# A change to a kernel

A Trainium2 kernel in raw Bass. Each change is traced through the code before it is run; then its result is given, and at the end why.

## The inputs

From the reference program:

~~~python
kernel_name = 'mk_adj_preln_d1_adj_r2_bc9330'
_drawn_inputs = setup_inputs
def setup_inputs(seed: int=0):
    np.random.seed(seed)
    _w = jnp.asarray
    def _rec_inputs():
        import jax
        import jax.numpy as jnp
        _gk = jax.random.key(seed)
        x = -0.0002928 + 1 * jax.random.normal(jax.random.fold_in(_gk, 1), (64, 128, 256), jnp.float32)
        _a = jax.random.bernoulli(jax.random.fold_in(_gk, 2), 0.125, (64, 128, 128))
        adj = _a.astype(jnp.int32)
        return (x, adj)
    x, adj = _rec_inputs()
    def _L0_gnn_setup():
        import jax, jax.numpy as jnp
        import numpy as np
        L = 3
        D = 256
        B, N = (8, 512)
        EPS = 1e-05
        def layernorm(x, gamma, beta):
            mu = jnp.mean(x, axis=-1, keepdims=True)
            var = jnp.var(x, axis=-1, keepdims=True)
            return (x - mu) * jax.lax.rsqrt(var + EPS) * gamma + beta
        key = jax.random.key(seed)
        ks = jax.random.split(key, 12)
        s = 1.0 / np.sqrt(D)
        node_features = jax.random.normal(ks[0], (B, N, D), dtype=jnp.float32)
        adjacency_matrix = jax.random.randint(ks[1], (B, N, N), 0, 2, dtype=jnp.int32)
        return {'node_features': node_features, 'adjacency_matrix': adjacency_matrix, 'attn_w': jax.random.normal(ks[2], (L, 2 * D), dtype=jnp.float32) * (1.0 / np.sqrt(2 * D)), 'attn_b': jax.random.normal(ks[3], (L,), dtype=jnp.float32) * 0.01, 'W1': jax.random.normal(ks[4], (L, D, 4 * D), dtype=jnp.float32) * s, 'b1': jnp.zeros((L, 4 * D), dtype=jnp.float32), 'W2': jax.random.normal(ks[5], (L, 4 * D, D), dtype=jnp.float32) * (1.0 / np.sqrt(4 * D)), 'b2': jnp.zeros((L, D), dtype=jnp.float32), 'g1': jnp.ones((L, D), dtype=jnp.float32), 'beta1': jnp.zeros((L, D), dtype=jnp.float32), 'g2': jnp.ones((L, D), dtype=jnp.float32), 'beta2': jnp.zeros((L, D), dtype=jnp.float32)}
    _L0_gnn_all = _L0_gnn_setup()
    _L0_gnn_in = {k: v for k, v in _L0_gnn_all.items() if k in ('attn_w', 'attn_b', 'W1', 'b1', 'W2', 'b2', 'g1', 'beta1', 'g2', 'beta2')}
    del _L0_gnn_all
    return {'x': x, 'adj': adj, 'L0_gnn_attn_w': _L0_gnn_in['attn_w'], 'L0_gnn_attn_b': _L0_gnn_in['attn_b'], 'L0_gnn_W1': _L0_gnn_in['W1'], 'L0_gnn_b1': _L0_gnn_in['b1'], 'L0_gnn_W2': _L0_gnn_in['W2'], 'L0_gnn_b2': _L0_gnn_in['b2'], 'L0_gnn_g1': _L0_gnn_in['g1'], 'L0_gnn_beta1': _L0_gnn_in['beta1'], 'L0_gnn_g2': _L0_gnn_in['g2'], 'L0_gnn_beta2': _L0_gnn_in['beta2']}
def setup_inputs(seed=0):
    import zlib
    import numpy as np
    out = dict(_drawn_inputs(seed))
    spreads = {'L0_gnn_b1': (0.0, 0.1),
     'L0_gnn_b2': (0.0, 0.1),
     'L0_gnn_g1': (1.0, 0.2),
     'L0_gnn_beta1': (0.0, 0.1),
     'L0_gnn_g2': (1.0, 0.2),
     'L0_gnn_beta2': (0.0, 0.1)}
    factors = {'L0_gnn_attn_b': 64.0}
    for name, (base, spread) in spreads.items():
        noise = np.random.default_rng([zlib.crc32(name.encode()), seed]).standard_normal(out[name].shape)
        drawn = base * np.exp(spread * noise) if base else spread * noise
        out[name] = jnp.asarray(drawn.astype(out[name].dtype))
    for name, factor in factors.items():
        out[name] = (out[name] * factor).astype(out[name].dtype)
    return out
~~~

## The kernel

This version passes the check below. Parts that the changes do not touch are left out, as marked.

~~~python
from contextlib import ExitStack
import concourse.bass as bass
from concourse import mybir
from concourse.alu_op_type import AluOpType as ALU
ACT = mybir.ActivationFunctionType
AX_X = mybir.AxisListType.X
F32 = mybir.dt.float32
F32R = mybir.dt.float32r
BF16 = mybir.dt.bfloat16
I32 = mybir.dt.int32
P = 128
GPI = 4
TOK = GPI * P
EPS = 1e-5
SLOPE = 0.2
BIG = 3.0e38
LAG = 2
def gnn_kernel(nc, x, adj, attn_w, attn_b, W1, b1, W2, b2, g1, beta1, g2, beta2, out):
    B, N, D = x.shape
    L, _, HID = W1.shape
    assert N == P and D % P == 0 and HID % P == 0 and B % GPI == 0
    ITEMS = B // GPI
    KD = D // P
    KH = HID // P
    BANKS = GPI * D // 512
    PER = GPI // BANKS
    STEPS = L * ITEMS
    assert KH % 4 == 0 and ITEMS % 2 == 0 and BANKS == 2 and KD == 2 and GPI * P == 512
    with ExitStack() as ctx:
        def sb(name, shape, dt=F32):
            return ctx.enter_context(nc.sbuf_tensor(name, shape, dt))
        def ps(name, shape):
            return ctx.enter_context(nc.psum_tensor(name, shape, F32))
        def sem(name):
            return ctx.enter_context(nc.semaphore(name))
        xs = sb("xs", [P, ITEMS, GPI, D])
        masked = sb("masked", [P, ITEMS, GPI, P], BF16)
        sij = sb("sij", [P, ITEMS, 2 * GPI])
        W1hi = sb("W1hi", [P, KD, HID], F32R)
        W1lo = sb("W1lo", [P, KD, HID], F32R)
        W2hi = sb("W2hi", [P, KH, D], F32R)
        W2lo = sb("W2lo", [P, KH, D], F32R)
        W1raw = sb("W1raw", [P, KD, HID])
        W2raw = sb("W2raw", [P, KH, D])
        aw = sb("aw", [P, L, 2, D])
# ... lines 46 to 59 stand in the diff
        eT = sb("eT", [P, GPI, P])
        tmax = sb("tmax", [P, GPI])
        negm = sb("negm", [P, GPI])
        den = sb("den", [P, GPI])
# ... lines 64 to 98 stand in the diff
        in_bn = sem("in_bn")
        in_mv = sem("in_mv")
        in_rs = sem("in_rs")
        in_nmr = sem("in_nmr")
# ... lines 103 to 109 stand in the diff
        t_ready = sem("t_ready")
        max_steps = sem("max_steps")
        exp_done = sem("exp_done")
        et_ready = sem("et_ready")
        et_copied = sem("et_copied")
        rden_ready = sem("rden_ready")
        agg_ready = sem("agg_ready")
        r_done = sem("r_done")
        bn1 = sem("bn1")
        mv1_done = sem("mv1_done")
# ... lines 120 to 127 stand in the diff
        w2_done = sem("w2_done")
        bn2 = sem("bn2")
        mv2_done = sem("mv2_done")
        f_free = sem("f_free")
        rs2_steps = sem("rs2_steps")
        x_done = sem("x_done")
        o_ready = sem("o_ready")
# ... lines 135 to 146 stand in the diff
                    body(l, 2 * j + head, 1)
                    body(l, 2 * j + head + 1, 0)
                for i in range(tail, ITEMS):
                    body(l, i, i % 2)
        def at(l, i, off):
            n = l * ITEMS + i + off
            if isinstance(n, int) and not 0 <= n < STEPS:
                return None
            return n
        def group(l, i, off):
            if isinstance(i, int):
                return (i + off) % ITEMS
# ... lines 159 to 212 stand in the diff
            nc.gpsimd.memset(ident[:, :], 0.0).then_inc(s_id, 1)
            nc.gpsimd.memset(mhalf[:, :], -0.5).then_inc(s_id, 1)
            nc.gpsimd.memset(epsc[:, :], EPS).then_inc(s_id, 1)
            pool.wait_ge(s_id, 3)
            nc.gpsimd.affine_select(out=ident[:, :], in_=ident[:, :], compare_op=ALU.not_equal, fill=1.0,
                                    base=0, pattern=[[-1, P]], channel_multiplier=1).then_inc(s_id, 1)
            def rstd(n, mv, mv_done, ve, rs, steps_sem):
                pool.wait_ge(mv_done, GPI * (n + 1))
                nc.gpsimd.tensor_tensor(ve[:, :], mv[:, :, 1], epsc[:, :], ALU.add).then_inc(steps_sem, 1)
                pool.wait_ge(steps_sem, 2 * n + 1)
                nc.gpsimd.tensor_tensor(rs[:, :], ve[:, :], mhalf[:, :], ALU.pow).then_inc(steps_sem, 1)
            def split_w1(l, c):
                cols = slice(c * P, (c + 1) * P)
                if l:
                    pool.wait_ge(u_ready, KH * (ITEMS * l - 1) + c + 1)
                nc.gpsimd.tensor_copy(W1hi[:, :, cols], W1raw[:, :, cols]).then_inc(w_hi, 1)
                pool.wait_ge(w_hi, 2 * (KH * l + c) + 1)
                nc.gpsimd.tensor_tensor(W1lo[:, :, cols], W1raw[:, :, cols], W1hi[:, :, cols].bitcast(F32),
                                        ALU.subtract).then_inc(w1_ready, 1)
            def split_w2(l, c):
                if l:
                    pool.wait_ge(w2_done, KH * (ITEMS * l - 1) + c + 1)
                nc.gpsimd.tensor_copy(W2hi[:, c, :], W2raw[:, c, :]).then_inc(w_hi, 1)
                pool.wait_ge(w_hi, 2 * (KH * l + c) + 2)
                nc.gpsimd.tensor_tensor(W2lo[:, c, :], W2raw[:, c, :], W2hi[:, c, :].bitcast(F32),
                                        ALU.subtract).then_inc(w2_ready, 1)
            def split_layer(l):
                pool.wait_ge(s_w1raw, 16 * (l + 1))
                pool.wait_ge(s_w2raw, 16 * (l + 1))
# ... lines 242 to 284 stand in the diff
                after(act, rden_ready, n)
                for q in range(GPI):
                    nc.scalar.activation(e[:, q, :], t[:, q, :], ACT.Exp, bias=negm[:, q:q + 1],
                                         accum_out=den[:, q:q + 1]).then_inc(exp_done, 1)
            def copy_eT(n):
# ... lines 290 to 301 stand in the diff
                after(act, glo_ready, m - 1)
                nc.scalar.activation(G[:, c % 2, :], U[:, c % 2, :], ACT.Gelu, bias=b1c[:, l, c:c + 1]).then_inc(gelu_done, 1)
# ... lines 304 to 320 stand in the diff
        @block.vector
# ... lines 322 to 383 stand in the diff
                dve.wait_ge(sjb_ready, n + 1)
                after(dve, exp_done, GPI * n)
                for q in range(GPI):
                    nc.vector.scalar_tensor_tensor(
                        out=t[:, q, :], in0=T[:, 0, q * P:(q + 1) * P], scalar=ssc[:, p, q:q + 1],
                        in1=masked[:, g, q, :], op0=ALU.add, op1=ALU.add).then_inc(t_ready, 1)
                dve.wait_ge(t_ready, GPI * (n + 1))
                nc.vector.scalar_tensor_tensor(out=t[:, :, :], in0=t[:, :, :], scalar=SLOPE, in1=t[:, :, :],
                                               op0=ALU.mult, op1=ALU.max).then_inc(max_steps, 1)
                dve.wait_ge(max_steps, 3 * n + 1)
                nc.vector.tensor_reduce(tmax[:, :], t[:, :, :], AX_X, ALU.max).then_inc(max_steps, 1)
                dve.wait_ge(max_steps, 3 * n + 2)
                nc.vector.tensor_scalar(negm[:, :], tmax[:, :], -1.0, None, ALU.mult).then_inc(max_steps, 1)
            def reciprocal(n):
                dve.wait_ge(exp_done, GPI * (n + 1))
                nc.vector.reciprocal(rden[:, :], den[:, :]).then_inc(rden_ready, 1)
            def residual(n, g):
                dve.wait_ge(rden_ready, n + 1)
                after(dve, ht_psum, KD * n)
                for q in range(GPI):
                    dve.wait_ge(agg_ready, BANKS * n + q // PER + 1)
                    nc.vector.scalar_tensor_tensor(
                        out=r[:, q, :], in0=T[:, q // PER, (q % PER) * D:(q % PER + 1) * D],
                        scalar=rden[:, q:q + 1], in1=xs[:, g, q, :], op0=ALU.mult, op1=ALU.add).then_inc(r_done, 1)
            def statistics1(n):
                for q in range(GPI):
                    dve.wait_ge(r_done, GPI * n + q + 1)
                    nc.vector.bn_stats(st1[:, q, :], r[:, q, :]).then_inc(bn1, 1)
            def aggregate1(n):
                for q in range(GPI):
                    nc.vector.bn_aggr(mv1[:, q, :], st1[:, q, :]).then_inc(mv1_done, 1)
            def normalise1(n):
                dve.wait_ge(rs1_steps, 2 * n + 2)
                for q in range(GPI):
                    nc.vector.tensor_scalar(r[:, q, :], r[:, q, :], mv1[:, q, 0:1], rs1[:, q:q + 1],
                                            ALU.subtract, ALU.mult).then_inc(n1_done, 1)
# ... lines 420 to 431 stand in the diff
                after(dve, w2_done, m - 3)
                nc.vector.tensor_tensor(Glo[c % 4][:, :], G[:, c % 2, :], Ghi[c % 4][:, :].bitcast(F32),
                                        ALU.subtract).then_inc(glo_ready, 1)
            def f_of(p, q):
                return F[:, p, q // PER, (q % PER) * D:(q % PER + 1) * D]
            def statistics2(n, p):
                dve.wait_ge(w2_done, KH * (n + 1))
                for q in range(GPI):
                    nc.vector.bn_stats(st2[:, q, :], f_of(p, q)).then_inc(bn2, 1)
            def aggregate2(n):
                for q in range(GPI):
                    nc.vector.bn_aggr(mv2[:, q, :], st2[:, q, :]).then_inc(mv2_done, 1)
            def centre2(n, g, p, l):
                for q in range(GPI):
                    dve.wait_ge(mv2_done, GPI * n + q + 1)
                    nc.vector.scalar_tensor_tensor(out=xs[:, g, q, :], in0=f_of(p, q), scalar=mv2[:, q, 0:1],
                                                   in1=g2r[:, l, :], op0=ALU.subtract, op1=ALU.mult).then_inc(f_free, 1)
            def finish2(n, g, l):
                dve.wait_ge(rs2_steps, 2 * n + 2)
                for q in range(GPI):
# ... lines 452 to 509 stand in the diff
            dve.wait_ge(bn2, GPI * STEPS)
            aggregate2(last)
            centre2(last, ITEMS - 1, last % 2, L - 1)
            finish2(last, ITEMS - 1, L - 1)
        @block.tensor
# ... lines 515 to 528 stand in the diff
            def aggregate(n, g):
                pe.wait_ge(et_copied, n + 1)
                pe.wait_ge(t_ready, GPI * (n + 1))
                for q in range(GPI):
                    last = nc.tensor.matmul(T[:, q // PER, (q % PER) * D:(q % PER + 1) * D], eT[:, q, :],
                                            xs[:, g, q, :], start=True, stop=True, skip_group_check=True)
                    if q % PER == PER - 1:
                        last.then_inc(agg_ready, 1)
            def transpose_h(n):
                pe.wait_ge(n1_done, GPI * (n + 1))
                for k in range(KD):
                    for q in range(GPI):
                        last = nc.tensor.transpose(T[:, k, q * P:(q + 1) * P], r[:, q, k * P:(k + 1) * P], ident[:, :])
                    last.then_inc(ht_psum, 1)
            def w1(n, p, l, c, first):
                m = KH * n + c
# ... lines 545 to 551 stand in the diff
                for at_, (w, h, k) in enumerate(pairs):
                    last = nc.tensor.matmul(U[:, c % 2, :], w[:, k, cols], h[:, k, :],
                                            start=(at_ == 0), stop=(at_ == len(pairs) - 1))
# ... lines 555 to 571 stand in the diff
                    pe.wait_ge(w2_ready, KH * l + c + 1)
                pe.wait_ge(gelu_done, 2 * m + 2)
                pe.wait_ge(glo_ready, m + 1)
                for q in range(GPI):
                    toks = slice(q * P, (q + 1) * P)
                    dst = F[:, p, q // PER, (q % PER) * D:(q % PER + 1) * D]
                    for g, w in ((Ghi[c % 4], W2hi), (Ghi[c % 4], W2lo), (Glo[c % 4], W2hi)):
                        last = nc.tensor.matmul(dst, g[:, toks], w[:, c, :], start=False, stop=(c == KH - 1),
# ... lines 580 to 586 stand in the diff
            transpose_h(0)
            sj_rows(1, 1)
            def body(l, i, p):
                n, nxt, far, prev = at(l, i, 0), at(l, i, 1), at(l, i, 2), at(l, i, -1)
                first = isinstance(i, int) and i == 0
                for c in range(KH):
                    w1(n, p, l, c, first)
                    if c < LAG:
                        if prev is not None:
# ... lines 596 to 611 stand in the diff
                w2(STEPS - 1, (STEPS - 1) % 2, L - 1, c, False)
_INS = ['x', 'adj', 'L0_gnn_attn_w', 'L0_gnn_attn_b', 'L0_gnn_W1', 'L0_gnn_b1', 'L0_gnn_W2', 'L0_gnn_b2',
        'L0_gnn_g1', 'L0_gnn_beta1', 'L0_gnn_g2', 'L0_gnn_beta2']
_OUTS = [((64, 128, 256), 'float32')]
def kernel(**inputs):
    import numpy as _np
    import concourse.bacc as _bacc
    from concourse import mybir as _mybir
    from concourse.bass_utils import run_bass_kernel_spmd as _run
    nc = _bacc.Bacc("TRN2", target_bir_lowering=False, num_devices=1)
    arrays, args = {}, []
    for name in _INS:
        a = _np.ascontiguousarray(inputs[name])
        arrays[f"in_{name}_dram"] = a
        args.append(nc.dram_tensor(f"in_{name}_dram", a.shape, _mybir.dt.from_np(a.dtype), kind="ExternalInput").ap())
    for i, (shape, dtype) in enumerate(_OUTS):
        dt = _mybir.dt.from_np(_np.dtype(dtype))
# ... lines 629 to 632 left out
~~~

## The check

Each version is built for the chip and then run in the instruction-level simulator with its race detector on. The run must end, and the outputs must be finite and agree with the reference within bounds. A version can fail by a data race, a semaphore race, a deadlock, NaN or inf, wrong values, a read of memory that it has not written, or a refusal by the build. The simulator fills memory that was never written with NaN and refuses most reads of bytes that still belong to an earlier tile.

## Change 1, to the kernel above

~~~diff
--- before.py
+++ after.py
@@ -46,14 +46,13 @@
         ab = sb("ab", [P, L])
         g2r = sb("g2r", [P, L, D])
         be2r = sb("be2r", [P, L, D])
-        b2s = sb("b2s", [P, L, D], F32R)
         b1c = sb("b1c", [P, L, KH])
         g1c = sb("g1c", [P, L, KD])
         be1c = sb("be1c", [P, L, KD])
+        b2c = sb("b2c", [P, L, KD])
         ident = sb("ident", [P, P])
-        identr = sb("identr", [P, P], F32R)
-        ones = sb("ones", [P, P], F32R)
-        xin = sb("xin", [P, 2, GPI, D])
+        xin = sb("xin", [P, GPI, D])
+        adjin = sb("adjin", [P, GPI, P], I32)
         ssc = sb("ssc", [P, 2, 2 * GPI])
         t = sb("t", [P, GPI, P])
         e = sb("e", [P, GPI, P])
@@ -64,35 +63,40 @@
         rden = sb("rden", [P, GPI])
         r = sb("r", [P, GPI, D])
         hT = sb("hT", [P, KD, TOK])
+        hTb = sb("hTb", [P, KD, TOK])
         Hhi = [sb(f"Hhi{b}", [P, KD, TOK], F32R) for b in range(2)]
         Hlo = [sb(f"Hlo{b}", [P, KD, TOK], F32R) for b in range(2)]
         G = sb("G", [P, 2, TOK])
         Ghi = [sb(f"Ghi{b}", [P, TOK], F32R) for b in range(4)]
         Glo = [sb(f"Glo{b}", [P, TOK], F32R) for b in range(4)]
         junk = sb("junk", [P, 2, D], BF16)
+        st0 = sb("st0", [P, GPI, 6])
         st1 = sb("st1", [P, GPI, 6])
         st2 = sb("st2", [P, GPI, 6])
+        mv0 = sb("mv0", [P, GPI, 2])
         mv1 = sb("mv1", [P, GPI, 2])
         mv2 = sb("mv2", [P, GPI, 2])
+        ve0 = sb("ve0", [P, GPI])
         ve1 = sb("ve1", [P, GPI])
         ve2 = sb("ve2", [P, GPI])
+        rs0 = sb("rs0", [P, GPI])
         rs1 = sb("rs1", [P, GPI])
         rs2 = sb("rs2", [P, GPI])
-        nmr = sb("nmr", [P, 2, GPI])
+        nmr = sb("nmr", [P, GPI])
         mhalf = sb("mhalf", [P, GPI])
         epsc = sb("epsc", [P, GPI])
         U = ps("U", [P, 2, 512])
         F = ps("F", [P, 2, BANKS, 512])
         T = ps("T", [P, 2, 512])
         s_const = sem("s_const")
+        s_const2 = sem("s_const2")
         s_w1raw = sem("s_w1raw")
         s_w2raw = sem("s_w2raw")
-        s_xin = [sem(f"s_xin{b}") for b in range(2)]
-        s_adj = [sem(f"s_adj{b}") for b in range(2)]
+        s_xin = sem("s_xin")
+        s_adj = sem("s_adj")
         s_out = sem("s_out")
         s_id = sem("s_id")
-        s_prep = sem("s_prep")
-        s_b2z = sem("s_b2z")
+        s_b2 = sem("s_b2")
         w1_ready = sem("w1_ready")
         w2_ready = sem("w2_ready")
         w_hi = sem("w_hi")
@@ -103,7 +107,9 @@
         x0_done = sem("x0_done")
         mask_done = sem("mask_done")
         mask_ready = sem("mask_ready")
+        dots0_done = sem("dots0_done")
         dots_done = sem("dots_done")
+        s0_ready = sem("s0_ready")
         s_ready = sem("s_ready")
         s_copied = sem("s_copied")
         sjb_ready = sem("sjb_ready")
@@ -120,8 +126,9 @@
         rs1_steps = sem("rs1_steps")
         n1_done = sem("n1_done")
         ht_psum = sem("ht_psum")
-        ht_full = sem("ht_full")
-        h_split = sem("h_split")
+        h_act = sem("h_act")
+        h_lo = sem("h_lo")
+        f_open = sem("f_open")
         u_ready = sem("u_ready")
         gelu_done = sem("gelu_done")
         glo_ready = sem("glo_ready")
@@ -135,12 +142,11 @@
         x_g = x.rearrange("(i q) n d -> i n q d", q=GPI)
         out_g = out.rearrange("(i q) n d -> i n q d", q=GPI)
         adj_g = adj.rearrange("(i q) n m -> i n q m", q=GPI)
-        adjin = [e[:, :, :].bitcast(I32), eT[:, :, :].bitcast(I32)]
-        CONSTS = 9
+        CONSTS = 6
         def steps(engine, body):
             for l in range(L):
                 head = 3 if l == 0 else 1
-                tail = ITEMS - 1 if l < L - 1 else ITEMS - 3
+                tail = ITEMS - 3 if l in (0, L - 1) else ITEMS - 1
                 for i in range(head):
                     body(l, i, i % 2)
                 with engine.Fori(0, (tail - head) // 2) as j:
@@ -159,54 +165,50 @@
             return i + off if off < 2 else (i + off) % ITEMS
         def layer(l, i, off):
             return (l * ITEMS + i + off) // ITEMS if isinstance(i, int) else l
+        def has_features(l, i):
+            return l == 0 and (not isinstance(i, int) or i + 3 < ITEMS)
         def after(engine, semaphore, value):
             if not isinstance(value, int) or value > 0:
                 engine.wait_ge(semaphore, value)
         block = ctx.enter_context(nc.Block())
         @block.sync
         def _(sp):
+            def load(n):
+                if not (isinstance(n, int) and n == 0):
+                    sp.wait_ge(x0_done, GPI * n)
+                    sp.wait_ge(mask_done, n)
+                sp.dma_start(xin[:, :, :], x_g[n, :, :, :]).then_inc(s_xin, 16)
+                sp.dma_start(adjin[:, :, :], adj_g[n, :, :, :]).then_inc(s_adj, 16)
+            load(0)
             sp.dma_start(aw[:, :, :, :].rearrange("p l a d -> p (l a d)"),
                          attn_w.rearrange("l a -> (l a)").partition_broadcast(P)).then_inc(s_const, 16)
             sp.dma_start(ab[:, :], attn_b.partition_broadcast(P)).then_inc(s_const, 16)
-            def load(j, b):
-                if not (isinstance(j, int) and j == 0):
-                    sp.wait_ge(x0_done, GPI * (2 * j + b - 1))
-                    sp.wait_ge(mask_done, 2 * j + b - 1)
-                sp.dma_start(xin[:, b, :, :], x_g[2 * j + b, :, :, :]).then_inc(s_xin[b], 16)
-                sp.dma_start(adjin[b], adj_g[2 * j + b, :, :, :]).then_inc(s_adj[b], 16)
-            load(0, 0)
-            load(0, 1)
+            for dst, src in ((g1c, g1), (be1c, beta1), (b2c, b2), (b1c, b1)):
+                sp.dma_start(dst[:, :, :], src.rearrange("l (k p) -> p l k", p=P),
+                             allow_slow_non_contiguous=True).then_inc(s_const, 16)
+            load(1)
             sp.dma_start(W1raw[:, :, :], W1[0].rearrange("(k p) f -> p k f", p=P)).then_inc(s_w1raw, 16)
             sp.dma_start(W2raw[:, :, :], W2[0].rearrange("(c p) d -> p c d", p=P)).then_inc(s_w2raw, 16)
-            for row in (0, 32):
-                sp.dma_start(r[row:row + 1, 0:L, :], b2.unsqueeze(0)).then_inc(s_const, 16)
-            sp.dma_start(g2r[:, :, :].rearrange("p l d -> p (l d)"),
-                         g2.rearrange("l d -> (l d)").partition_broadcast(P)).then_inc(s_const, 16)
-            sp.dma_start(be2r[:, :, :].rearrange("p l d -> p (l d)"),
-                         beta2.rearrange("l d -> (l d)").partition_broadcast(P)).then_inc(s_const, 16)
-            sp.dma_start(b1c[:, :, :], b1.rearrange("l (c p) -> p l c", p=P), allow_slow_non_contiguous=True).then_inc(s_const, 16)
-            sp.dma_start(g1c[:, :, :], g1.rearrange("l (k p) -> p l k", p=P), allow_slow_non_contiguous=True).then_inc(s_const, 16)
-            sp.dma_start(be1c[:, :, :], beta1.rearrange("l (k p) -> p l k", p=P), allow_slow_non_contiguous=True).then_inc(s_const, 16)
-            with sp.Fori(1, ITEMS // 2) as j:
-                load(j, 0)
-                load(j, 1)
-            for l in range(1, L):
+            for dst, src in ((g2r, g2), (be2r, beta2)):
+                sp.dma_start(dst[:, :, :].rearrange("p l d -> p (l d)"),
+                             src.rearrange("l d -> (l d)").partition_broadcast(P)).then_inc(s_const2, 16)
+            with sp.Fori(2, ITEMS) as n:
+                load(n)
+            def load_weights(l):
                 sp.wait_ge(w1_ready, KH * l)
                 sp.wait_ge(w2_ready, KH * l)
                 sp.dma_start(W1raw[:, :, :], W1[l].rearrange("(k p) f -> p k f", p=P)).then_inc(s_w1raw, 16)
                 sp.dma_start(W2raw[:, :, :], W2[l].rearrange("(c p) d -> p c d", p=P)).then_inc(s_w2raw, 16)
+            for l in range(1, L):
+                load_weights(l)
             sp.wait_ge(x0_done, GPI * ITEMS)
-            for b in range(2):
-                sp.dma_start(xin[:, b, :, :], x_g[b, :, :, :]).then_inc(s_xin[b], 16)
-            def store(j, b):
-                sp.wait_ge(o_ready, 2 * j + b + 1)
-                sp.dma_start(out_g[2 * j + b, :, :, :], xs[:, 2 * j + b, :, :]).then_inc(s_out, 16)
-            with sp.Fori(0, ITEMS // 2 - 1) as j:
-                for b in range(2):
-                    store(j, b)
-                    sp.dma_start(xin[:, b, :, :], x_g[2 * j + b + 2, :, :, :]).then_inc(s_xin[b], 16)
-            store(ITEMS // 2 - 1, 0)
-            store(ITEMS // 2 - 1, 1)
+            sp.dma_start(xin[:, :, :], x_g[0, :, :, :]).then_inc(s_xin, 16)
+            with sp.Fori(0, ITEMS - 1) as g:
+                sp.wait_ge(o_ready, g + 1)
+                sp.dma_start(xin[:, :, :], x_g[g + 1, :, :, :]).then_inc(s_xin, 16)
+                sp.dma_start(out_g[g, :, :, :], xs[:, g, :, :]).then_inc(s_out, 16)
+            sp.wait_ge(o_ready, ITEMS)
+            sp.dma_start(out_g[ITEMS - 1, :, :, :], xs[:, ITEMS - 1, :, :]).then_inc(s_out, 16)
             sp.wait_ge(s_out, 16 * ITEMS)
         @block.gpsimd
         def _(pool):
@@ -242,43 +244,36 @@
                 for c in range(KH):
                     split_w1(l, c)
                     split_w2(l, c)
-            def input_rstd(j, b):
-                if not (isinstance(j, int) and j == 0):
-                    pool.wait_ge(x0_done, GPI * (2 * j + b - 1))
-                rstd(2 * j + b, (mv1, mv2)[b], in_mv, (ve1, ve2)[b], (rs1, rs2)[b], in_rs)
-            input_rstd(0, 0)
-            input_rstd(0, 1)
-            with pool.Fori(1, ITEMS // 2) as j:
-                input_rstd(j, 0)
-                input_rstd(j, 1)
+            rstd(0, mv0, in_mv, ve0, rs0, in_rs)
+            rstd(1, mv0, in_mv, ve0, rs0, in_rs)
             split_layer(0)
+            rstd(2, mv0, in_mv, ve0, rs0, in_rs)
             rstd(0, mv1, mv1_done, ve1, rs1, rs1_steps)
-            def output(n, g, p):
+            def output(n, g):
                 pool.wait_ge(x_done, GPI * (n + 1))
-                pool.wait_ge(s_xin[p], 16 * (ITEMS // 2) + 8 * (g + 2 - p))
-                nc.gpsimd.tensor_tensor(xs[:, g, :, :], xs[:, g, :, :], xin[:, p, :, :], ALU.add).then_inc(o_ready, 1)
+                pool.wait_ge(s_xin, 16 * (ITEMS + g + 1))
+                nc.gpsimd.tensor_tensor(xs[:, g, :, :], xs[:, g, :, :], xin[:, :, :], ALU.add).then_inc(o_ready, 1)
             def body(l, i, p):
+                if has_features(l, i):
+                    rstd(i + 3, mv0, in_mv, ve0, rs0, in_rs)
                 if at(l, i, 1) is not None:
                     rstd(at(l, i, 1), mv1, mv1_done, ve1, rs1, rs1_steps)
                 if at(l, i, -1) is not None:
                     rstd(at(l, i, -1), mv2, mv2_done, ve2, rs2, rs2_steps)
                     if layer(l, i, -1) == L - 1:
-                        output(at(l, i, -1), group(l, i, -1), 1 - p)
+                        output(at(l, i, -1), group(l, i, -1))
                 if isinstance(i, int) and i == ITEMS - 1 and l < L - 1:
                     split_layer(l + 1)
             steps(pool, body)
             rstd(STEPS - 1, mv2, mv2_done, ve2, rs2, rs2_steps)
-            output(STEPS - 1, ITEMS - 1, (STEPS - 1) % 2)
+            output(STEPS - 1, ITEMS - 1)
         @block.scalar
         def _(act):
-            def features(i, b):
-                act.wait_ge(in_nmr, i + 1)
-                for q in range(GPI):
-                    nc.scalar.activation(xs[:, i, q, :], xin[:, b, q, :], ACT.Relu, bias=nmr[:, b, q:q + 1],
-                                         scale=(rs1, rs2)[b][:, q:q + 1]).then_inc(x0_done, 1)
-            with act.Fori(0, ITEMS // 2) as j:
-                features(2 * j, 0)
-                features(2 * j + 1, 1)
+            def features(n):
+                act.wait_ge(in_nmr, n + 1)
+                for q in range(GPI):
+                    nc.scalar.activation(xs[:, n, q, :], xin[:, q, :], ACT.Relu, bias=nmr[:, q:q + 1],
+                                         scale=rs0[:, q:q + 1]).then_inc(x0_done, 1)
             def exps(n):
                 act.wait_ge(max_steps, 3 * (n + 1))
                 after(act, et_ready, n)
@@ -290,12 +285,15 @@
                 act.wait_ge(et_ready, n + 1)
                 after(act, agg_ready, BANKS * n)
                 nc.scalar.copy(eT[:, :, :], T[:, 1, :].rearrange("p (q j) -> p q j", q=GPI)).then_inc(et_copied, 1)
-            def affine_h(n, l):
-                after(act, h_split, 2 * KD * n)
+            def affine_h(n, l, p):
+                after(act, h_lo, KD * n)
+                after(act, u_ready, KH * (n - 1))
+                after(act, f_open, n)
                 for k in range(KD):
                     act.wait_ge(ht_psum, KD * n + k + 1)
-                    nc.scalar.activation(hT[:, k, :], T[:, k, :], ACT.Identity, bias=be1c[:, l, k:k + 1],
-                                         scale=g1c[:, l, k:k + 1]).then_inc(ht_full, 1)
+                    for dst, bias in ((hT, be1c), (Hhi[p], be1c), (hTb, b2c)):
+                        nc.scalar.activation(dst[:, k, :], T[:, k, :], ACT.Identity, bias=bias[:, l, k:k + 1],
+                                             scale=g1c[:, l, k:k + 1]).then_inc(h_act, 1)
             def gelu(n, l, c):
                 m = KH * n + c
                 act.wait_ge(u_ready, m + 1)
@@ -304,17 +302,23 @@
                 after(act, w2_done, m - 3)
                 nc.scalar.activation(Ghi[c % 4][:, :], U[:, c % 2, :], ACT.Gelu, bias=b1c[:, l, c:c + 1]).then_inc(gelu_done, 1)
             act.wait_ge(s_const, 16 * CONSTS)
+            act.wait_ge(s_b2, 1)
+            features(0)
             exps(0)
+            features(1)
             copy_eT(0)
-            affine_h(0, 0)
+            features(2)
             exps(1)
+            affine_h(0, 0, 0)
             def body(l, i, p):
                 for c in range(KH):
                     gelu(at(l, i, 0), l, c)
-                    if c == 0 and at(l, i, 1) is not None:
+                    if c == 1 and at(l, i, 1) is not None:
                         copy_eT(at(l, i, 1))
+                    if c == 4 and has_features(l, i):
+                        features(i + 3)
                     if c == 5 and at(l, i, 1) is not None:
-                        affine_h(at(l, i, 1), layer(l, i, 1))
+                        affine_h(at(l, i, 1), layer(l, i, 1), 1 - p)
                     if c == 7 and at(l, i, 2) is not None:
                         exps(at(l, i, 2))
             steps(act, body)
@@ -322,62 +326,54 @@
         def _(dve):
             dve.wait_ge(s_id, 4)
             dve.wait_ge(s_const, 16 * CONSTS)
-            nc.vector.tensor_copy(identr[:, :], ident[:, :]).then_inc(s_prep, 1)
-            nc.vector.tensor_scalar(ones[:, :], ident[:, :], 0.0, 1.0, ALU.mult, ALU.add).then_inc(s_prep, 1)
-            nc.vector.tensor_scalar(b2s[:, :, :], aw[:, :, 0, :], 0.0, 0.0, ALU.mult, ALU.mult).then_inc(s_prep, 1)
-            dve.wait_ge(s_prep, 3)
-            for row in (0, 32):
-                nc.vector.tensor_copy(b2s[row:row + 1, :, :], r[row:row + 1, 0:L, :]).then_inc(s_prep, 1)
-            dve.wait_ge(s_prep, 5)
-            nc.vector.tensor_tensor(b2s[32:33, :, :], r[32:33, 0:L, :], b2s[32:33, :, :].bitcast(F32),
-                                    ALU.subtract).then_inc(s_prep, 1)
-            def dots(m, g, l):
-                for a in range(2):
-                    for q in range(GPI):
-                        if a * GPI + q >= 2:
-                            dve.wait_ge(dots_done, 2 * GPI * m + a * GPI + q - 1)
-                        nc.vector.scalar_tensor_tensor(
-                            out=junk[:, q % 2, :], in0=xs[:, g, q, :], scalar=1.0, in1=aw[:, l, a, :], op0=ALU.mult,
-                            op1=ALU.mult, accum_out=sij[:, g, a * GPI + q:a * GPI + q + 1]).then_inc(dots_done, 1)
-                dve.wait_ge(dots_done, 2 * GPI * (m + 1))
-                nc.vector.tensor_scalar(sij[:, g, 0:GPI], sij[:, g, 0:GPI], ab[:, l:l + 1], None,
-                                        ALU.add).then_inc(s_ready, 1)
-            def statistics(i, j, b):
-                dve.wait_ge(s_xin[b], 16 * (j + 1))
-                for q in range(GPI):
-                    nc.vector.bn_stats((st1, st2)[b][:, q, :], xin[:, b, q, :]).then_inc(in_bn, 1)
-                dve.wait_ge(s_adj[b], 16 * (j + 1))
-                dve.wait_ge(in_bn, GPI * (i + 1))
+            nc.vector.tensor_tensor(b2c[:, :, :], b2c[:, :, :], be1c[:, :, :], ALU.add).then_inc(s_b2, 1)
+            def dots(m, g, l, a, done, ready):
+                for q in range(GPI):
+                    if a * GPI + q >= 2:
+                        dve.wait_ge(done, 2 * GPI * m + a * GPI + q - 1)
+                    nc.vector.scalar_tensor_tensor(
+                        out=junk[:, q % 2, :], in0=xs[:, g, q, :], scalar=1.0, in1=aw[:, l, a, :], op0=ALU.mult,
+                        op1=ALU.mult, accum_out=sij[:, g, a * GPI + q:a * GPI + q + 1]).then_inc(done, 1)
+                if a == 1:
+                    dve.wait_ge(done, 2 * GPI * (m + 1))
+                    nc.vector.tensor_scalar(sij[:, g, 0:GPI], sij[:, g, 0:GPI], ab[:, l:l + 1], None,
+                                            ALU.add).then_inc(ready, 1)
+            def statistics0(n):
+                dve.wait_ge(s_xin, 16 * (n + 1))
+                for q in range(GPI):
+                    nc.vector.bn_stats(st0[:, q, :], xin[:, q, :]).then_inc(in_bn, 1)
+            def aggregate0(n):
+                for q in range(GPI):
+                    nc.vector.bn_aggr(mv0[:, q, :], st0[:, q, :]).then_inc(in_mv, 1)
+            def minus_mean(n):
+                dve.wait_ge(in_rs, 2 * n + 2)
+                nc.vector.scalar_tensor_tensor(out=nmr[:, :], in0=mv0[:, :, 0], scalar=-1.0, in1=rs0[:, :],
+                                               op0=ALU.mult, op1=ALU.mult).then_inc(in_nmr, 1)
+            def mask(n):
+                dve.wait_ge(s_adj, 16 * (n + 1))
                 nc.vector.scalar_tensor_tensor(
-                    out=masked[:, i, :, :], in0=adjin[b], scalar=-1.0,
+                    out=masked[:, n, :, :], in0=adjin[:, :, :], scalar=-1.0,
                     in1=ident[:, :].unsqueeze(1).broadcast_to([P, GPI, P]), op0=ALU.mult,
                     op1=ALU.is_ge).then_inc(mask_done, 1)
-                for q in range(GPI):
-                    nc.vector.bn_aggr((mv1, mv2)[b][:, q, :], (st1, st2)[b][:, q, :]).then_inc(in_mv, 1)
-            def minus_mean(i, b):
-                dve.wait_ge(mask_done, i + 1)
-                nc.vector.tensor_scalar(masked[:, i, :, :], masked[:, i, :, :], -BIG, None, ALU.mult).then_inc(mask_ready, 1)
-                dve.wait_ge(in_rs, 2 * i + 2)
-                nc.vector.scalar_tensor_tensor(out=nmr[:, b, :], in0=(mv1, mv2)[b][:, :, 0], scalar=-1.0,
-                                               in1=(rs1, rs2)[b][:, :],
-                                               op0=ALU.mult, op1=ALU.mult).then_inc(in_nmr, 1)
-            def input_dots(i):
-                dve.wait_ge(x0_done, GPI * (i + 1))
-                dots(i, i, 0)
-            statistics(0, 0, 0)
-            minus_mean(0, 0)
-            with dve.Fori(0, ITEMS // 2 - 1) as j:
-                for b in range(2):
-                    i = 2 * j + b
-                    statistics(i + 1, j + b, 1 - b)
-                    input_dots(i)
-                    minus_mean(i + 1, 1 - b)
-            statistics(ITEMS - 1, ITEMS // 2 - 1, 1)
-            input_dots(ITEMS - 2)
-            minus_mean(ITEMS - 1, 1)
-            input_dots(ITEMS - 1)
-            def copy_s(n, g, p):
-                dve.wait_ge(s_ready, n + 1)
+            def scale_mask(n):
+                dve.wait_ge(mask_done, n + 1)
+                nc.vector.tensor_scalar(masked[:, n, :, :], masked[:, n, :, :], -BIG, None, ALU.mult).then_inc(mask_ready, 1)
+            def features(n):
+                statistics0(n)
+                dve.wait_ge(in_bn, GPI * (n + 1))
+                aggregate0(n)
+                mask(n)
+                minus_mean(n)
+                scale_mask(n)
+            def first_dots(n, a):
+                if a == 0:
+                    dve.wait_ge(x0_done, GPI * (n + 1))
+                dots(n, n, 0, a, dots0_done, s0_ready)
+            def copy_s(n, g, p, l):
+                if l == 0:
+                    dve.wait_ge(s0_ready, n + 1)
+                else:
+                    dve.wait_ge(s_ready, n - ITEMS + 1)
                 after(dve, t_ready, GPI * (n - 1))
                 nc.vector.tensor_copy(ssc[:, p, :], sij[:, g, :]).then_inc(s_copied, 1)
             def scores(n, g, p):
@@ -420,12 +416,9 @@
             def split_h(n, p):
                 after(dve, u_ready, KH * (n - 1))
                 for k in range(KD):
-                    dve.wait_ge(ht_full, KD * n + k + 1)
-                    nc.vector.tensor_copy(Hhi[p][:, k, :], hT[:, k, :]).then_inc(h_split, 1)
-                for k in range(KD):
-                    dve.wait_ge(h_split, 2 * KD * n + k + 1)
+                    dve.wait_ge(h_act, 3 * (KD * n + k) + 2)
                     nc.vector.tensor_tensor(Hlo[p][:, k, :], hT[:, k, :], Hhi[p][:, k, :].bitcast(F32),
-                                            ALU.subtract).then_inc(h_split, 1)
+                                            ALU.subtract).then_inc(h_lo, 1)
             def split_g(n, c):
                 m = KH * n + c
                 dve.wait_ge(gelu_done, 2 * m + 2)
@@ -452,58 +445,89 @@
                     dve.wait_ge(f_free, GPI * n + q + 1)
                     nc.vector.scalar_tensor_tensor(out=xs[:, g, q, :], in0=xs[:, g, q, :], scalar=rs2[:, q:q + 1],
                                                    in1=be2r[:, l, :], op0=ALU.mult, op1=ALU.add).then_inc(x_done, 1)
-            def next_dots(n, g, l):
+            def next_dots(n, g, l, a):
                 if l + 1 < L:
                     dve.wait_ge(x_done, GPI * (n + 1))
-                    dots(n + ITEMS, g, l + 1)
-            copy_s(0, 0, 0)
+                    dots(n, g, l + 1, a, dots_done, s_ready)
+            features(0)
+            first_dots(0, 0)
+            first_dots(0, 1)
+            copy_s(0, 0, 0, 0)
             scores(0, 0, 0)
+            features(1)
             reciprocal(0)
             residual(0, 0)
             statistics1(0)
             dve.wait_ge(bn1, GPI)
             aggregate1(0)
+            first_dots(1, 0)
+            first_dots(1, 1)
+            copy_s(1, 1, 1, 0)
             normalise1(0)
+            features(2)
             split_h(0, 0)
-            copy_s(1, 1, 1)
             scores(1, 1, 1)
+            dve.wait_ge(s_const2, 16 * 2)
             def body(l, i, p):
                 n, nxt, far, prev = at(l, i, 0), at(l, i, 1), at(l, i, 2), at(l, i, -1)
+                feat = i + 3 if has_features(l, i) else None
+                first_far = l == 0 and (not isinstance(i, int) or i + 2 < ITEMS)
                 for c in range(KH):
+                    if c == 2 and feat is not None:
+                        dve.wait_ge(in_bn, GPI * (feat + 1))
                     if c == 3 and nxt is not None:
                         dve.wait_ge(bn1, GPI * (nxt + 1))
                     if c == 4 and prev is not None:
                         dve.wait_ge(bn2, GPI * (prev + 1))
                     split_g(n, c)
-                    if c == 3 and nxt is not None:
-                        aggregate1(nxt)
-                    if c == 4 and prev is not None:
-                        aggregate2(prev)
-                    if c == 0 and nxt is not None:
-                        reciprocal(nxt)
-                    if c == 1 and nxt is not None:
-                        residual(nxt, group(l, i, 1))
-                    if c == 2 and nxt is not None:
-                        statistics1(nxt)
-                    if c == 3 and prev is not None:
-                        statistics2(prev, 1 - p)
+                    if c == 0:
+                        if nxt is not None:
+                            reciprocal(nxt)
+                        if first_far:
+                            first_dots(far, 0)
+                    if c == 1 and feat is not None:
+                        statistics0(feat)
+                    if c == 2:
+                        if feat is not None:
+                            aggregate0(feat)
+                        if nxt is not None:
+                            residual(nxt, group(l, i, 1))
+                            statistics1(nxt)
+                    if c == 3:
+                        if nxt is not None:
+                            aggregate1(nxt)
+                        if prev is not None:
+                            statistics2(prev, 1 - p)
+                        if feat is not None:
+                            minus_mean(feat)
                     if c == 4:
+                        if prev is not None:
+                            aggregate2(prev)
                         if nxt is not None:
                             normalise1(nxt)
                         if prev is not None:
                             centre2(prev, group(l, i, -1), 1 - p, layer(l, i, -1))
-                    if c == 5 and prev is not None:
-                        finish2(prev, group(l, i, -1), layer(l, i, -1))
+                        if first_far:
+                            first_dots(far, 1)
+                    if c == 5:
+                        if far is not None:
+                            copy_s(far, group(l, i, 2), p, 0 if first_far else 1)
+                        if prev is not None:
+                            finish2(prev, group(l, i, -1), layer(l, i, -1))
+                        if feat is not None:
+                            mask(feat)
                     if c == 6:
                         if nxt is not None:
                             split_h(nxt, 1 - p)
-                        if far is not None:
-                            copy_s(far, group(l, i, 2), p)
+                        if feat is not None:
+                            scale_mask(feat)
+                        if prev is not None:
+                            next_dots(prev, group(l, i, -1), layer(l, i, -1), 0)
                     if c == 7:
-                        if prev is not None:
-                            next_dots(prev, group(l, i, -1), layer(l, i, -1))
                         if far is not None:
                             scores(far, group(l, i, 2), p)
+                        if prev is not None:
+                            next_dots(prev, group(l, i, -1), layer(l, i, -1), 1)
             steps(dve, body)
             last = STEPS - 1
             statistics2(last, last % 2)
@@ -515,14 +539,14 @@
         def _(pe):
             def sj_rows(n, p):
                 pe.wait_ge(s_copied, n + 1)
-                after(pe, ht_full, KD * (n - 1) + 1)
+                after(pe, h_act, 3 * KD * (n - 1) + 3)
                 for q in range(GPI):
                     last = nc.tensor.transpose(T[:, 0, q * P:(q + 1) * P],
                                                ssc[:, p, GPI + q:GPI + q + 1].to_broadcast([P, P]), ident[:, :])
                 last.then_inc(sjb_ready, 1)
             def transpose_e(n):
                 pe.wait_ge(exp_done, GPI * (n + 1))
-                after(pe, ht_full, KD * n)
+                after(pe, h_act, 3 * KD * n)
                 for q in range(GPI):
                     last = nc.tensor.transpose(T[:, 1, q * P:(q + 1) * P], e[:, q, :], ident[:, :])
                 last.then_inc(et_ready, 1)
@@ -545,7 +569,8 @@
                 if first:
                     pe.wait_ge(w1_ready, KH * l + c + 1)
                 if c == 0:
-                    pe.wait_ge(h_split, 2 * KD * (n + 1))
+                    pe.wait_ge(h_act, 3 * KD * (n + 1))
+                    pe.wait_ge(h_lo, KD * (n + 1))
                 after(pe, gelu_done, 2 * (m - 1))
                 cols = slice(c * P, (c + 1) * P)
                 pairs = [(w, h, k) for w, h in ((W1hi, Hhi[p]), (W1hi, Hlo[p]), (W1lo, Hhi[p])) for k in range(KD)]
@@ -555,17 +580,13 @@
                 last.then_inc(u_ready, 1)
             def open_f(n, p):
                 after(pe, f_free, GPI * (n - 1))
-                for bank in range(BANKS):
-                    nc.tensor.matmul(F[:, p, bank, :].rearrange("p (a d) -> p a d", a=PER), ones[:, :],
-                                     b2s[:, layer_of[0], :].unsqueeze(1).broadcast_to([P, PER, D]),
-                                     start=True, stop=False, skip_group_check=True)
                 for q in range(GPI):
                     for k in range(KD):
-                        for h in (Hhi[p], Hlo[p]):
-                            c0 = (q % PER) * D + k * P
-                            nc.tensor.matmul(F[:, p, q // PER, c0:c0 + P], h[:, k, q * P:(q + 1) * P], identr[:, :],
-                                             start=False, stop=False, skip_group_check=True)
-            layer_of = [0]
+                        c0 = (q % PER) * D + k * P
+                        last = nc.tensor.matmul(F[:, p, q // PER, c0:c0 + P], hTb[:, k, q * P:(q + 1) * P], ident[:, :],
+                                                is_transpose=True, start=(q % PER == 0 and k == 0), stop=False,
+                                                skip_group_check=True)
+                last.then_inc(f_open, 1)
             def w2(n, p, l, c, first):
                 m = KH * n + c
                 if first:
@@ -580,7 +601,6 @@
                                                 skip_group_check=True)
                 last.then_inc(w2_done, 1)
             pe.wait_ge(s_id, 4)
-            pe.wait_ge(s_prep, 6)
             sj_rows(0, 0)
             transpose_e(0)
             aggregate(0, 0)
@@ -596,16 +616,15 @@
                             w2(prev, 1 - p, layer(l, i, -1), KH - LAG + c, False)
                     else:
                         if c == LAG:
-                            layer_of[0] = l
                             open_f(n, p)
                         w2(n, p, l, c - LAG, first)
-                    if c == 0 and nxt is not None:
+                    if c == 1 and nxt is not None:
                         transpose_e(nxt)
-                    if c == 1 and nxt is not None:
+                    if c == 2 and nxt is not None:
                         aggregate(nxt, group(l, i, 1))
                     if c == 5 and nxt is not None:
                         transpose_h(nxt)
-                    if c == 7 and far is not None:
+                    if c == 6 and far is not None:
                         sj_rows(far, p)
             steps(pe, body)
             for c in range(KH - LAG, KH):
~~~

### Trace

1. Hunks in order.
- Buffers: b2s, identr and ones go; b2c, adjin, hTb, st0, mv0, ve0 and rs0 come. xin and nmr lose their second slot.
- Semaphores: s_const2, single s_xin and s_adj, s_b2, dots0_done, s0_ready, h_act, h_lo and f_open arrive. s_prep, s_b2z, ht_full and h_split leave.
- CONSTS goes from 9 to 6, the tail in `steps` changes, and `has_features` is new.
- SP: the loads become single slot, and the final x reload goes through s_xin.
- Pool: the input-rstd loop is replaced by `rstd(0..2, mv0, ...)` in the prologue and `rstd(i + 3, mv0, ...)` in the body; `output` uses s_xin.
- ACT: `features(n)` is spread over prologue and body; `affine_h` writes hT, Hhi and hTb.
- DVE: input statistics, mask and dots are interleaved with the main pipeline.
- PE: waits move to h_act and h_lo; `open_f` becomes transposes of hTb into F; the trip positions of transpose_e, aggregate and sj_rows shift.

2. Space. Per partition, b2s frees 3072 bytes, identr and ones 1024, and the second xin slot 4096. Against that adjin takes 2048, hTb 4096, and the small tiles a few hundred. The total shrinks.

3. Constants. The s_const increments are aw, ab and the four of `for dst, src in ((g1c, g1), ...)`, which is 6 × 16 = 96, matching `16 * CONSTS`. g2r and be2r go to s_const2, awaited as 32 by DVE before the body. b2c becomes b2 + beta1 under s_b2, and ACT waits `act.wait_ge(s_b2, 1)` before any use. Every new name has a writer before its reader.

4. Is the single xin slot safe? `load(n)` waits `x0_done >= GPI * n` and `mask_done >= n`. For n = 1 these are 4 and 1: all four Relus of item 0 are done, and so is the mask. The DVE bn_stats reads of item 0 precede, through in_bn, in_mv, in_rs and in_nmr, those Relus. The slot is free when refilled. For the final phase, reload g + 1 waits `o_ready >= g + 1`, and `output` waits 16 * (17 + g). The numbers agree.

5. Is nmr, now single, overwritten early? `minus_mean(n)` follows `statistics0(n)`, which waits s_xin 16(n + 1), and SP issued that load only after x0_done reached 4n. The earlier readers are finished. rs0 follows the same chain through in_mv.

6. `scores` reads masked without waiting on mask_ready. For item 0, `scale_mask(0)` precedes the dots on DVE, and `copy_s` waits s0_ready, raised by a later DVE instruction. The Trainium skill's PSUM page describes the VectorE queue as strict FIFO, so this is a same-queue chain with a semaphore wait after later work, not a bare back-to-back read. No failure follows from the printed lines.

7. Now the prologue waits across engines, by hand. DVE: `features(0)` needs s_xin 16, then produces in_mv = 4. Pool `rstd(0, mv0, ...)` waits in_mv 4 and raises in_rs to 2. DVE passes `in_rs >= 2` and raises in_nmr to 1. ACT `features(0)` brings x0_done to 4. SP, past its constants, issues load(1). DVE goes through `first_dots(0, ...)`, copy_s(0) and scores(0), with PE `sj_rows(0, 0)` supplying sjb_ready 1.

8. DVE `features(1)`: s_xin reaches 32, in_mv goes to 8, Pool's second rstd raises in_rs to 4, and in_nmr becomes 2. ACT has run exps(0), then runs features(1) (x0_done = 8) and goes to copy_eT(0). SP, after load(1), issues W1raw and W2raw, so Pool's `split_layer(0)` can finish: for l = 0 its waits are s_w1raw 16, s_w2raw 16 and its own w_hi counts.

9. DVE continues with `reciprocal(0)` (exp_done 4), `residual(0, 0)` (agg_ready 1 and 2, from PE aggregate(0) after et_copied 1), statistics1(0), and aggregate1(0), which raises mv1_done to 4. Then come first_dots(1, ...), with x0_done 8 met, and copy_s(1). All of these can be met.

10. The next DVE lines are
`normalise1(0)`
`features(2)`
and normalise1 begins `dve.wait_ge(rs1_steps, 2 * n + 2)`, so rs1_steps must be 2. Who raises rs1_steps? Only Pool's `rstd(n, mv1, mv1_done, ve1, rs1, rs1_steps)`, and its first call is `rstd(0, mv1, mv1_done, ve1, rs1, rs1_steps)`.

11. Where does Pool stand? Its order is `split_layer(0)`, then `rstd(2, mv0, in_mv, ve0, rs0, in_rs)`, then `rstd(0, mv1, ...)`. The item-2 call begins `pool.wait_ge(mv_done, GPI * (n + 1))` with mv_done = in_mv and n = 2, so it needs in_mv 12. in_mv stands at 8 after features(0) and features(1). Increments 9 to 12 come only from `aggregate0(2)`, inside DVE `features(2)`, which stands after normalise1(0) in DVE's stream.

12. Could some other path raise either count? in_mv is raised only in aggregate0, and the body's calls start at feat = 3, after the prologue. rs1_steps is passed only to the mv1 calls. Each engine runs its own stream with one program counter, as the Trainium skill's architecture page states, so neither wait can be stepped over. DVE holds at rs1_steps 2 with the count at 0; Pool holds at in_mv 12 with the count at 8. The cycle is closed and does not depend on timing.

13. The others then stall: PE at `pe.wait_ge(n1_done, 4)` in transpose_h(0), ACT at `features(2)` on in_nmr 3, SP in load(3) at the latest, on x0_done 12. The body is never entered.

14. The remaining places, briefly. `open_f` starts each bank once, at `q % PER == 0 and k == 0`; the other transposes touch disjoint columns, and the later w2 matmuls add onto bits that, by the PSUM page, an fp32 transpose sets. Operands are fp32 in and fp32 out. In `affine_h`, h_act counts 3 per k; split_h waits 3(2n + k) + 2, after the Hhi write, and sj_rows(n) waits 6(n - 1) + 3, after the third read of bank 0. These agree. The body order is consistent too: Pool serves the mv0, mv1 and mv2 calls, and DVE supplies them at c = 2, 3 and 4. Only the prologue has the two orders reversed.

15. Weighing. Operands, space and the early hand-offs give no build refusal and no earlier race in the printed lines. The fault certain on every schedule is the DVE and Pool cycle between normalise1(0) and rstd(2, mv0). The forecast is a hang in the prologue, before any output is stored.

Verdict before the run: it deadlocks (chance of passing: 2 in 100).

### Result

The version deadlocked.

~~~text
DeadlockException: Deadlock detected!
simulate(): machine quiescent with 49 timeline(s) still parked — deadlock:
  core 0 I-196: parked on SemWait { wait: SyncWait { sync_type: semaphore, id: 113, ant_name: Some("in_mv"), wait_mode: sem_ge_imm, wait_value: Some(12), wait_reg: None }, receive_overhead_ns: 35 }
  core 0 I-2219: parked on SemWait { wait: SyncWait { sync_type: semaphore, id: 135, ant_name: Some("rs1_steps"), wait_mode: sem_ge_imm, wait_value: Some(2), wait_reg: None }, receive_overhead_ns: 7 }
[cut]
~~~

## Trying a fix

Steps 10 to 12 found this: the in_mv 12 park is Pool's rstd(2, mv0), the rs1_steps 2 park is DVE's normalise1(0). The same slip recurs on ACT: exps(1) precedes affine_h(0, 0, 0), though scores(1), through split_h(0) and sj_rows(1), needs its h_act counts. Both pairs need exchanging.

~~~diff
--- before.py
+++ after.py
@@ -248,6 +248,6 @@
             rstd(1, mv0, in_mv, ve0, rs0, in_rs)
             split_layer(0)
+            rstd(0, mv1, mv1_done, ve1, rs1, rs1_steps)
             rstd(2, mv0, in_mv, ve0, rs0, in_rs)
-            rstd(0, mv1, mv1_done, ve1, rs1, rs1_steps)
             def output(n, g):
                 pool.wait_ge(x_done, GPI * (n + 1))
@@ -309,6 +309,6 @@
             copy_eT(0)
             features(2)
+            affine_h(0, 0, 0)
             exps(1)
-            affine_h(0, 0, 0)
             def body(l, i, p):
                 for c in range(KH):
~~~

Pool now answers mv1_done 4 before it waits for in_mv 12, so normalise1(0) ends and features(2) follows. ACT then raises h_act to 6, which feeds split_h(0) and sj_rows(1) before exps(1) waits for max_steps 6. No count or tile changes. The body's waits also find their producers in order. What remains is a race or a wrong value that the hang hid, chiefly in open_f's transposes; a pass is likely. Chance of passing: 85 in 100.

The patched version passed the check.

The run confirms that the two swaps together leave no deadlock and that values and races pass; the patched version was not run on a chip. Neither hunk was run alone, so the need for the ACT swap rests on the code. The patch cures the fault, adds no wait and keeps the whole change. "Both pairs need exchanging" is too strong for the first: moving DVE's `features(2)` ahead of `normalise1(0)` would also break that cycle.

## Why change 1 failed

The deciding rule, from the code and the Trainium skill's architecture page, is that each engine runs its own instruction stream and a semaphore wait holds it; a producer placed behind that wait cannot serve it. The same rule decides the second cycle, on ACT. The earlier kernel was protected in both places: DVE made every input `statistics` and `minus_mean` call before `normalise1(0)`, so Pool could finish every input rstd, and ACT called `affine_h(0, 0)` before `exps(1)`. A chip would hang too.

The trace in hindsight. Steps 10 to 12 decided it and hold. The counts reached, 8 and 0, follow from the code, since the message does not show them.

Step 14 is incomplete. It checked h_act's thresholds ("These agree") but not ACT's order, so it missed the second cycle, and its closing sentence on the prologue covers one reversed pair where there were two.

The first result settles the Pool and DVE cycle. It does not by itself settle step 6's unwaited mask_ready, since that run stopped in the prologue; the patched version keeps those lines and passed with the race detector on.

To carry over. When a prologue is interleaved across engines, write the call order of each engine side by side and check, for every wait, that its producer does not stand behind a wait fed, directly or through other engines, by later work of the waiting engine. Continue after the first cycle, since it can hide another, as it hid ACT's here.
